# Top-k threshold search kept as a positive trial value across ScalarE, GpSimd and VectorE, with two reorderings in the step schedule

A Trainium2 kernel in raw Bass, reviewed for correctness before it was run.

## The reference

~~~python
import numpy as np
import jax
import jax.numpy as jnp
def _softmax(x, axis=-1):
    return jax.nn.softmax(x, axis=axis)
def _gelu(x):
    return jax.nn.gelu(x, approximate=True)
def _silu(x):
    return jax.nn.silu(x)
def _sigmoid(x):
    return jax.nn.sigmoid(x)
def _layernorm(x, axis=-1, eps=1e-05):
    m = jnp.mean(x, axis=axis, keepdims=True)
    v = jnp.var(x, axis=axis, keepdims=True)
    return (x - m) / jnp.sqrt(v + eps)
def _scatter_add(tgt, idx, src, axis=0):
    return tgt.at[idx].add(src)
def _segment_sum(src, seg, n):
    return jax.ops.segment_sum(src, seg, n)
kernel_name = 'mk_xattn_ffn_d1_seqx_r8_baec4b'
def setup_inputs(seed: int=0):
    np.random.seed(seed)
    _w = jnp.asarray
    def _rec_inputs():
        import jax
        import jax.numpy as jnp
        _rk = jax.random.key(seed)
        x = -0.0002928 + 1 * jax.random.normal(jax.random.fold_in(_rk, 1), (4, 256, 128), jnp.float32)
        _lenS = 256 - jax.random.randint(jax.random.fold_in(_rk, 7), (4,), 0, max(1, 256 // 4) + 1, jnp.int32)
        _lenS2 = 1601 - jax.random.randint(jax.random.fold_in(_rk, 8), (4,), 0, max(1, 1601 // 4) + 1, jnp.int32)
        _ctx_1024P = jax.random.normal(jax.random.fold_in(_rk, 11), (4, 16, 128), jnp.float32)
        _ctx_1024c = jax.random.dirichlet(jax.random.fold_in(_rk, 511), 0.3 * jnp.ones((16,), jnp.float32), (4, 1601))
        _ctx_1024t = jnp.einsum('bsk,bkd->bsd', _ctx_1024c, _ctx_1024P)
        _ctx_1024t = _ctx_1024t * jax.lax.rsqrt(jnp.mean(jnp.square(_ctx_1024t)) + 1e-12) * 0.953939
        ctx_1024 = -1.39393e-06 + 0.999914 * (_ctx_1024t + 0.3 * jax.random.normal(jax.random.fold_in(_rk, 611), (4, 1601, 128), jnp.float32))
        return (x, ctx_1024)
    x, ctx_1024 = _rec_inputs()
    def _L0_xattn_setup():
        import math
        import jax, jax.numpy as jnp
        import numpy as np
        N_HEADS = 16
        TOPK_FACTOR = 0.5
        key = jax.random.key(seed)
        ks = jax.random.split(key, 11)
        B, L, D = (2, 256, 128)
        s = 0.02
        return {'q': jax.random.normal(ks[0], (B, L, D), jnp.float32), 'k': jax.random.normal(ks[1], (B, L, D), jnp.float32), 'v': jax.random.normal(ks[2], (B, L, D), jnp.float32), 'Wq': jax.random.normal(ks[3], (D, D), jnp.float32) * s, 'bq': jnp.zeros((D,), jnp.float32), 'Wk': jax.random.normal(ks[4], (D, D), jnp.float32) * s, 'bk': jnp.zeros((D,), jnp.float32), 'Wv': jax.random.normal(ks[5], (D, D), jnp.float32) * s, 'bv': jnp.zeros((D,), jnp.float32), 'Wo': jax.random.normal(ks[6], (D, D), jnp.float32) * s, 'bo': jnp.zeros((D,), jnp.float32)}
    _L0_xattn_all = _L0_xattn_setup()
    _L0_xattn_in = {k: v for k, v in _L0_xattn_all.items() if k in ('Wq', 'bq', 'Wk', 'bk', 'Wv', 'bv', 'Wo', 'bo')}
    del _L0_xattn_all
    def _L0_ffn_setup():
        import jax, jax.numpy as jnp
        import numpy as np
        LN_EPS = 1e-12
        key = jax.random.key(seed)
        ks = jax.random.split(key, 8)
        B, S, H, I, E = (4, 256, 128, 512, 8)
        sH = 1.0 / np.sqrt(H)
        sI = 1.0 / np.sqrt(I)
        return {'hidden_states': jax.random.normal(ks[0], (B, S, H), dtype=jnp.float32), 'Wr': jax.random.uniform(ks[1], (E, H), jnp.float32, -sH, sH), 'W1': jax.random.uniform(ks[2], (E, H, I), jnp.float32, -sH, sH), 'b1': jax.random.uniform(ks[3], (E, I), jnp.float32, -sH, sH), 'Wo': jax.random.uniform(ks[4], (I, H), jnp.float32, -sI, sI), 'bo': jax.random.uniform(ks[5], (H,), jnp.float32, -sI, sI), 'gamma': jnp.ones((H,), jnp.float32), 'beta': jnp.zeros((H,), jnp.float32)}
    _L0_ffn_all = _L0_ffn_setup()
    _L0_ffn_in = {k: v for k, v in _L0_ffn_all.items() if k in ('Wr', 'W1', 'b1', 'Wo', 'bo', 'gamma', 'beta')}
    del _L0_ffn_all
    return {'x': x, 'ctx_1024': ctx_1024, 'L0_xattn_Wq': _L0_xattn_in['Wq'], 'L0_xattn_bq': _L0_xattn_in['bq'], 'L0_xattn_Wk': _L0_xattn_in['Wk'], 'L0_xattn_bk': _L0_xattn_in['bk'], 'L0_xattn_Wv': _L0_xattn_in['Wv'], 'L0_xattn_bv': _L0_xattn_in['bv'], 'L0_xattn_Wo': _L0_xattn_in['Wo'], 'L0_xattn_bo': _L0_xattn_in['bo'], 'L0_ffn_Wr': _L0_ffn_in['Wr'], 'L0_ffn_W1': _L0_ffn_in['W1'], 'L0_ffn_b1': _L0_ffn_in['b1'], 'L0_ffn_Wo': _L0_ffn_in['Wo'], 'L0_ffn_bo': _L0_ffn_in['bo'], 'L0_ffn_gamma': _L0_ffn_in['gamma'], 'L0_ffn_beta': _L0_ffn_in['beta']}
def reference(x, ctx_1024, L0_xattn_Wq, L0_xattn_bq, L0_xattn_Wk, L0_xattn_bk, L0_xattn_Wv, L0_xattn_bv, L0_xattn_Wo, L0_xattn_bo, L0_ffn_Wr, L0_ffn_W1, L0_ffn_b1, L0_ffn_Wo, L0_ffn_bo, L0_ffn_gamma, L0_ffn_beta):
    import jax
    import jax.numpy as jnp
    def _L0_xattn_ref(q, k, v, Wq, bq, Wk, bk, Wv, bv, Wo, bo):
        import math
        import jax, jax.numpy as jnp
        import numpy as np
        N_HEADS = 16
        TOPK_FACTOR = 0.5
        B, Lq, D = q.shape
        Lk = k.shape[1]
        H = N_HEADS
        d_k = D // H
        Q = (q @ Wq.T + bq).reshape(B, Lq, H, d_k).transpose(0, 2, 1, 3)
        K = (k @ Wk.T + bk).reshape(B, Lk, H, d_k).transpose(0, 2, 1, 3)
        V = (v @ Wv.T + bv).reshape(B, Lk, H, d_k).transpose(0, 2, 1, 3)
        scores = jnp.einsum('bhqd,bhkd->bhqk', Q, K) / math.sqrt(d_k)
        topk = max(1, int(TOPK_FACTOR * Lk))
        topk_scores, topk_idx = jax.lax.top_k(scores, topk)
        sm = jax.nn.softmax(topk_scores, axis=-1)
        b_idx = jnp.arange(B)[:, None, None, None]
        h_idx = jnp.arange(H)[None, :, None, None]
        q_idx = jnp.arange(Lq)[None, None, :, None]
        attn = jnp.zeros_like(scores).at[b_idx, h_idx, q_idx, topk_idx].set(sm)
        ctx = jnp.einsum('bhqk,bhkd->bhqd', attn, V)
        ctx = ctx.transpose(0, 2, 1, 3).reshape(B, Lq, H * d_k)
        return ctx @ Wo.T + bo
    def _L0_ffn_ref(hidden_states, Wr, W1, b1, Wo, bo, gamma, beta):
        import jax, jax.numpy as jnp
        import numpy as np
        LN_EPS = 1e-12
        B, S, H = hidden_states.shape
        E = Wr.shape[0]
        x = hidden_states.reshape(-1, H)
        router_logits = x @ Wr.T
        expert_idx = jnp.argmax(jax.nn.softmax(router_logits, axis=-1), axis=-1)
        inter = jnp.zeros((x.shape[0], W1.shape[2]), dtype=x.dtype)
        for e in range(E):
            mask = (expert_idx == e)[:, None].astype(x.dtype)
            inter = inter + mask * jax.nn.gelu(x @ W1[e] + b1[e], approximate=False)
        y = inter @ Wo + bo + x
        mu = jnp.mean(y, axis=-1, keepdims=True)
        var = jnp.mean(jnp.square(y - mu), axis=-1, keepdims=True)
        out = (y - mu) * jax.lax.rsqrt(var + LN_EPS) * gamma + beta
        return out.reshape(B, S, H)
    x = x + _L0_xattn_ref(_layernorm(x, axis=-1), ctx_1024, ctx_1024, L0_xattn_Wq, L0_xattn_bq, L0_xattn_Wk, L0_xattn_bk, L0_xattn_Wv, L0_xattn_bv, L0_xattn_Wo, L0_xattn_bo)
    x = x + _L0_ffn_ref(_layernorm(x, axis=-1), L0_ffn_Wr, L0_ffn_W1, L0_ffn_b1, L0_ffn_Wo, L0_ffn_bo, L0_ffn_gamma, L0_ffn_beta)
    return x
_drawn_inputs = setup_inputs
def setup_inputs(seed=0):
    import zlib
    import numpy as np
    out = dict(_drawn_inputs(seed))
    spreads = {'L0_xattn_bq': (0.0, 2.0),
     'L0_xattn_bk': (0.0, 2.0),
     'L0_xattn_bv': (0.0, 0.1),
     'L0_xattn_bo': (0.0, 0.1),
     'L0_ffn_gamma': (1.0, 0.2),
     'L0_ffn_beta': (0.0, 0.1)}
    factors = {'L0_xattn_Wq': 5.948, 'L0_xattn_Wk': 5.331, 'L0_ffn_b1': 6.172, 'L0_ffn_bo': 3.989}
    for name, (base, spread) in spreads.items():
        noise = np.random.default_rng([zlib.crc32(name.encode()), seed]).standard_normal(out[name].shape)
        drawn = base * np.exp(spread * noise) if base else spread * noise
        out[name] = jnp.asarray(drawn.astype(out[name].dtype))
    for name, factor in factors.items():
        out[name] = (out[name] * factor).astype(out[name].dtype)
    return out
~~~

## The kernel before

This version passed the check below.

Parts that the change does not touch are left out, as marked.

~~~python
from contextlib import ExitStack
import numpy as np
import concourse.bass as bass
from concourse import mybir
F32 = mybir.dt.float32
BF16 = mybir.dt.bfloat16
I32 = mybir.dt.int32
ALU = mybir.AluOpType
ACT = mybir.ActivationFunctionType
AX = mybir.AxisListType
P = 128
B, L, D = 4, 256, 128
NK = 1601
H, DH = 16, 8
TOPK = NK // 2
NI, NE = 512, 8
KC = 13
KR = NK - (KC - 1) * P
QT = L // P
G = 2 * QT
NG = B * H * QT // G
NT = B * H * QT
RING = 4
CUT = 1024
PART = DH * 3
NSEG = 8
SEG = NK // NSEG
NV = 24
AIM = 8
LAST_AIM = 9
LEAN = 0.2
SHIFT = 1.0
SLOPE = 1.0 / (2 * NK * 0.4)
STIFF = 600.0
BISECT = 48
BIG = 1e30
LOST = 1024.0
MOST = P * (int(LOST) + 1)
QSCALE = float(1.0 / np.sqrt(DH))
def build(nc, x, ctx, ctxT, WqT, bq, WkT, bk, WvT, bv, WoT, bo, WrT, W1, b1, Wf, bf, gamma, beta,
          ident_in, blocks_in, heads_in, ranks_in, firsts_in, picks_in, out):
    with ExitStack() as es:
        def sb(name, shape, dt=F32):
            return es.enter_context(nc.sbuf_tensor(name, shape, dt))
        def sem(name):
            return es.enter_context(nc.semaphore(name))
        k_parts = nc.dram_tensor("k_parts", [B * H * PART, NK], BF16).ap()
        q_parts = [nc.dram_tensor(f"q_parts{g}", [B * H * PART, L], BF16).ap() for g in range(3)]
        S = sb("S", [P, RING * G * NK])
        y = [sb(f"y{i}", [P, NK]) for i in range(2)]
        E = [sb(f"E{i}", [P, NK]) for i in range(2)]
        signs = sb("signs", [P, G, NK], mybir.dt.int8)
        kst_flat = sb("kst", [P, 4 * NK], BF16)
        kst = kst_flat[:].rearrange("p (a k) -> p a k", a=4)
        qst = sb("qst", [P, 4, L], BF16)
        PT = [sb(f"PT{i}", [P, KC, P]) for i in range(2)]
        V_all = sb("V_all", [P, KC, B * D])
        heads_q = sb("heads_q", [P, NG * G * DH])
        cand = sb("cand", [P, G, NSEG * 8])
        cand2 = sb("cand2", [P, G, NSEG * 8])
        top = sb("top", [P, G, NV])
        hit = sb("hit", [P, G, NV - 1])
        pick = sb("pick", [P, 2 * G, NV - 1])
        sums = sb("sums", [P, 2 * G])
        thr4, nxt = sums[:, 0:G], sums[:, G:2 * G]
        found = sb("found", [P, G])
        c_one4 = sb("c_one4", [P, G])
        trial = sb("trial", [P, G])
        rank = sb("rank", [P, G])
        seg8 = sb("seg8", [P, G])
        bad = sb("bad", [P, G])
        bad2 = sb("bad2", [P, G])
        badf = sb("badf", [1, 1])
        badi = sb("badi", [1, G + 1], I32)
        mx = sb("mx", [P, G, 2])
        shift = sb("shift", [P, NT])
        unit = sb("unit", [P, NT])
        nthr = sb("nthr", [P, NT])
        thr = sb("thr", [P, NT])
        nmax = sb("nmax", [P, NT])
        sgn = sb("sgn", [P, NT])
        fprev = sb("fprev", [P, NT])
        step_c = sb("step_c", [P, NT])
        ratio = sb("ratio", [P, NT])
        Z = sb("Z", [P, NT])
        c_aim = sb("c_aim", [P, G // 2])
        c_one = sb("c_one", [P, G // 2])
        c_stiff = sb("c_stiff", [P, G // 2])
        c_neg = sb("c_neg", [P, G // 2])
        g_wait, a_wait = sb("g_wait", [P, G // 2]), sb("a_wait", [P, 2])
        g_f = sb("g_f", [P, G // 2])
        g_df = sb("g_df", [P, G // 2])
        g_num = sb("g_num", [P, G // 2])
        g_old = sb("g_old", [P, G // 2])
        g_den = sb("g_den", [P, G // 2])
        g_r = sb("g_r", [P, G // 2])
        g_e = sb("g_e", [P, G // 2])
        g_d = sb("g_d", [P, G // 2])
        lo, hi, mid, cnt, keep, w0, w1, w2 = (sb(n, [P, 1]) for n in ("lo", "hi", "mid", "cnt", "keep", "w0", "w1", "w2"))
# ... lines 100 to 109 left out
        ps = es.enter_context(nc.psum_tensor("ps", [P, 8, 512], F32))
# ... lines 111 to 139 left out
        mean = carve(QT * H).rearrange("p (t h) -> p t h", t=QT)
        sig = carve(QT * H).rearrange("p (t h) -> p t h", t=QT)
        stats = carve(QT * 6).rearrange("p (t s) -> p t s", t=QT)
        agg = carve(QT * 2).rearrange("p (t s) -> p t s", t=QT)
        rstd = carve(QT)
        assert used[0] <= RING * G * NK
        T = QT * P
        def carve_from(slot):
# ... lines 148 to 169 left out
        assert used[0] <= 3 * G * NK
        assert NE + (NE + 2) // 3 < KC and NI == 4 * P and B == 4
        def w1_at(e, c):
            return (V_all[:, e, c * P:c * P + P] if c < 3 else
# ... lines 174 to 220 left out
        s_cnt = [sem(f"s_cnt{i}") for i in range(4)]
        s_thr = [sem(f"s_thr{i}") for i in range(4)]
        s_top = sem("s_top")
        s_badr = sem("s_badr")
# ... lines 225 to 262 left out
        NW = 6
        NCONST = 11
        ps_heads = ps[:, 3, P:P + G * DH]
        ps_bad = ps[0:1, 3, 2 * P:2 * P + G]
        CHAIN = [0, 1, 2, 6]
        UP = [0, 0, 4, 0]
# ... lines 269 to 273 left out
        ps_mask = ps[:, 2, 0:T]
        def S_at(slot, k, a=0, n=NK):
            return S[:, bass.ds((slot * G + k) * NK + a, n)]
        def col(t, n=1):
            return bass.ds(t, n)
        def steps(eng, run):
# ... lines 280 to 289 left out
        def _(sp):
# ... lines 291 to 349 left out
            def epilogue_loads(s):
                if s == NG - 1:
                    sp.wait_ge(s_av, NT // B * (B - 1))
                    sp.dma_start(V_all[:, 0:NE, 0:3 * P], W1[:, :, 0:3 * P].rearrange("e d n -> d e n")).then_inc(s_ew, 16)
                    for e in range(0, NE, 3):
# ... lines 355 to 357 left out
                if s == NG:
                    sp.wait_ge(s_p, G * (NG - RING + 1))
                    for b in range(B):
                        sp.dma_start(xb[b].rearrange("p (n d) -> p n d", n=QT),
                                     x[b * T:b * T + T, :].rearrange("(n p) d -> p n d", p=P)).then_inc(s_ex, 16)
                    sp.dma_start(b1s[0:NE, :], b1).then_inc(s_ew, 16)
                    sp.wait_ge(s_sc, 2 * NT)
                    sp.dma_start(picks, picks_in).then_inc(s_epk, 16)
                if s == NG + 1:
                    sp.wait_ge(s_p, G * (NG - RING + 2))
                    sp.dma_start(wfs, Wf.rearrange("(c p) d -> p c d", p=P)).then_inc(s_ew, 16)
            def run(s, on):
# ... lines 370 to 380 left out
        def _(pool):
            for i in range(2):
                pool.memset(cx[i][:, :, D:D + 1], 1.0)
            pool.memset(ones[:], 1.0)
            pool.memset(eps5[:], 1e-5)
            pool.memset(eps12[:], 1e-12)
            pool.memset(c_aim[:], float(NK - 2 * (TOPK - AIM)))
            pool.memset(c_one[:], 1.0)
            pool.memset(c_one4[:], 1.0)
            pool.memset(c_stiff[:], STIFF)
            pool.memset(c_neg[:], -1.0)
            pool.memset(ratio[:], 1.0)
            pool.drain().then_inc(s_cset1, 1)
            pool.memset(kst_flat[:], 0.0)
            pool.memset(qst[:], 0.0)
            pool.drain().then_inc(s_cset, 1)
            def correct(g, r, h):
                c = col(g * G + h * G // 2, G // 2)
                pool.wait_ge(s_cnt[r], G * g + (h + 1) * G // 2)
                pool.tensor_tensor(g_wait[:], c_one[:], c_one[:], ALU.mult)
                pool.tensor_tensor(g_f[:], sgn[:, c], c_aim[:], ALU.add)
                pool.drain()
                if r > 0:
                    pool.tensor_tensor(g_df[:], fprev[:, c], g_f[:], ALU.subtract)
                    pool.tensor_tensor(g_old[:], ratio[:, c], c_stiff[:], ALU.mult)
                    pool.drain()
                    pool.tensor_tensor(g_num[:], step_c[:, c], g_df[:], ALU.mult)
                    pool.tensor_tensor(g_den[:], g_df[:], g_df[:], ALU.mult)
                    pool.drain()
                    pool.tensor_tensor(g_num[:], g_num[:], g_old[:], ALU.add)
                    pool.tensor_tensor(g_den[:], g_den[:], c_stiff[:], ALU.add)
                    pool.drain()
                    pool.tensor_tensor(g_den[:], g_den[:], c_neg[:], ALU.pow)
                    pool.drain()
                    pool.tensor_tensor(g_r[:], g_num[:], g_den[:], ALU.mult)
                    pool.drain()
                    pool.tensor_scalar(g_r[:], g_r[:], 0.4, 2.2, ALU.max, ALU.min)
                    pool.drain()
                    pool.tensor_tensor(g_d[:], g_f[:], g_r[:], ALU.mult)
                else:
                    pool.tensor_tensor(g_d[:], g_f[:], c_one[:], ALU.mult)
                if r < 2:
                    pool.tensor_tensor(fprev[:, c], g_f[:], c_one[:], ALU.mult)
                    if r > 0:
                        pool.tensor_tensor(ratio[:, c], g_r[:], c_one[:], ALU.mult)
                    pool.drain()
                    pool.tensor_tensor(step_c[:, c], g_d[:], c_one[:], ALU.mult)
                else:
                    pool.drain()
                    pool.tensor_scalar(g_num[:], g_d[:], 0.0, 2 * LEAN, ALU.max, ALU.mult)
                    pool.tensor_scalar(g_den[:], g_d[:], 1 - LEAN, 2.0 * (LAST_AIM - AIM), ALU.mult, ALU.add)
                    pool.drain()
                    pool.tensor_tensor(g_d[:], g_num[:], g_den[:], ALU.add)
                    pool.drain()
                pool.tensor_tensor(g_e[:], g_d[:], unit[:, c], ALU.mult)
                pool.drain()
                pool.tensor_tensor(nthr[:, c], nthr[:, c], g_e[:], ALU.subtract).then_inc(s_thr[r + 1], 1)
            def settle(g):
                n = NV - 1
                pool.wait_ge(s_top, g + 1)
                pool.tensor_tensor(hit[:], ranks[:].unsqueeze(1).broadcast_to([P, G, n]),
                                   rank[:].unsqueeze(2).broadcast_to([P, G, n]), ALU.subtract)
                pool.tensor_tensor(bad2[:], top[:, :, 1], trial[:], ALU.subtract)
                pool.drain()
                pool.tensor_scalar(hit[:], hit[:], 0.0, None, ALU.is_equal)
                pool.tensor_scalar(bad2[:], bad2[:], 0.0, None, ALU.is_lt)
                pool.drain()
                pool.tensor_tensor(pick[:, 0:G, :], hit[:], top[:, :, 0:n], ALU.mult)
                pool.tensor_tensor(pick[:, G:2 * G, :], hit[:], top[:, :, 1:n + 1], ALU.mult)
                pool.drain()
                while n > 3:
                    m = (n + 1) // 2
                    pool.tensor_tensor(pick[:, :, 0:n - m], pick[:, :, 0:n - m], pick[:, :, m:n], ALU.add)
                    pool.drain()
                    n = m
                pool.tensor_tensor(pick[:, :, 0], pick[:, :, 0], pick[:, :, 1], ALU.add)
                pool.drain()
                pool.tensor_tensor(sums[:], pick[:, :, 0], pick[:, :, 2], ALU.add)
                pool.drain()
                pool.tensor_tensor(bad[:], seg8[:], thr4, ALU.subtract)
                pool.tensor_scalar(found[:], thr4, 0.0, None, ALU.is_gt)
                pool.tensor_tensor(thr[:, col(g * G, G)], thr4, c_one4[:], ALU.mult)
                pool.tensor_tensor(nxt, nxt, thr4, ALU.subtract)
                pool.drain()
                pool.tensor_scalar(bad[:], bad[:], 0.0, None, ALU.is_lt)
                pool.tensor_scalar(nxt, nxt, 0.0, None, ALU.is_equal)
                pool.drain()
                pool.tensor_tensor(bad[:], bad[:], bad2[:], ALU.mult)
                pool.drain()
                pool.tensor_tensor(bad[:], bad[:], found[:], ALU.mult)
# ... lines 471 to 475 left out
            def run(s, on):
                if on[1]:
                    for h in range(2):
                        correct(s - 1, 0, h)
                if not on[0] and s == NG:
                    pool.wait_ge(s_ex, 16 * B)
                    for h in range(B):
# ... lines 483 to 489 left out
                if on[2]:
                    settle(s - 2)
                if not on[0] and s == NG:
                    pool.wait_ge(s_epk, 16)
                    pool.tensor_copy(picks_b, picks).then_inc(s_epb, 1)
            steps(pool, run)
            pool.wait_ge(s_p, G * (NG - RING + 3))
            for h in range(B):
                pool.wait_ge(s_xn, h + 1)
# ... lines 499 to 503 left out
        def _(act):
            act.wait_ge(s_cset1, 1)
            act.wait_ge(s_w, 16 * NW)
            for b in range(B + 1):
                if b < B:
                    act.wait_ge(s_pst, b + 1)
                    act.activation(rstd, agg[:, :, 1], ACT.Sqrt, bias=eps5[:]).then_inc(s_psd, 1)
                if b > 0:
                    act.wait_ge(s_kr, b)
                    act.activation(kp[(b - 1) % 2][1], kres, ACT.Copy).then_inc(s_k1, 1)
                if b < B:
                    act.wait_ge(s_k, b + 1)
                    if b >= 2:
                        act.wait_ge(s_pout[b % 2], 12 * 16)
                        act.wait_ge(s_kr, b - 1)
                    act.activation(kf[b % 2], psf[:, 0:NK], ACT.Identity, bias=bkc[:])
                    act.activation(kp[b % 2][0], psf[:, 0:NK], ACT.Identity, bias=bkc[:]).then_inc(s_kc, 1)
                if b > 0:
                    act.wait_ge(s_vmc, b)
                    act.activation(sig, var, ACT.Sqrt).then_inc(s_sg, 1)
                if b < B:
                    act.wait_ge(s_pxt, b + 1)
                    act.activation(xnT, ps[:, 6, 0:L], ACT.Copy).then_inc(s_pxc, 1)
            act.wait_ge(s_st0, B)
            def count(g, r, k):
                t = g * G + k
                if r == 0:
                    if k == 0 and (not isinstance(g, int) or g >= 1):
                        act.wait_ge(s_cnt[3], G * g)
                    act.wait_ge(s_ev, 2 * G * g + 2 * k + 2)
                elif k % 2 == 0:
                    act.wait_ge(s_thr[r], 2 * g + k // 2 + 1)
                    act.activation(a_wait[:, k // 2:k // 2 + 1], ones[:], ACT.Copy)
                act.activation(signs[:, k, :], S_at(g % RING, k), ACT.Sign, bias=nthr[:, col(t)],
                               accum_out=sgn[:, col(t)]).then_inc(s_cnt[r], 1)
            def copy_transposed(g, k):
                act.wait_ge(s_t, g * G + k + 1)
                if k >= 2 or not isinstance(g, int) or g >= 1:
                    act.wait_ge(s_av, g * G + k - 1)
                for i in range(3):
                    act.activation(PT[k % 2][:, 4 * i:4 * i + 4, :],
                                   ps[:, 4 + i, :].rearrange("p (c q) -> p c q", c=4), ACT.Copy)
                act.activation(PT[k % 2][0:KR, 12, :], ps[0:KR, 7, 0:P], ACT.Copy).then_inc(s_cb, 1)
            def heads_back(h):
                act.wait_ge(s_hb, h + 1)
                act.activation(ecnT[h], ps_chain(h), ACT.Copy).then_inc(s_hc, 1)
            def deviation(h):
                act.wait_ge(s_st1, h + 1)
                act.activation(estd[h], eag[h][:, :, 1], ACT.Sqrt, bias=eps5[:]).then_inc(s_sd1, 1)
            def normed_T(h):
                act.wait_ge(s_xt, h + 1)
                act.activation(xnT2[h], ps_chain(h), ACT.Copy).then_inc(s_xc, 1)
            def choice_T(h):
                act.wait_ge(s_ot, h + 1)
# ... lines 558 to 563 left out
            def last_deviation(h):
                act.wait_ge(s_st2, h + 1)
                act.activation(estd[h], eag[h][:, :, 1], ACT.Sqrt, bias=eps12[:]).then_inc(s_sd2, 1)
            def early_parts(s, k):
                for b in range(B - 1):
# ... lines 569 to 573 left out
                        normed_T(b)
                    if (s, k) == (NG + 1, 0):
                        choice_T(b)
                if (s, k) == (NG + 3, 0):
                    gelu(0)
            def run(s, on):
                for k in range(G):
                    if on[1]:
                        count(s - 1, k, 0)
                        count(s - 1, k, 1)
                    if on[3]:
                        t = (s - 3) * G + k
                        if k == 0:
                            act.wait_ge(s_sel, s - 2)
                        if k >= 2 or not isinstance(s, int) or s > 3:
                            act.wait_ge(s_t, t - 1)
                        act.activation(E[k % 2][:], S_at((s - 3) % RING, k), ACT.Exp,
                                       bias=nmax[:, col(t)]).then_inc(s_exp, 1)
                    if k in (1, 2) and on[3]:
                        copy_transposed(s - 3, k - 1)
                    if k == 0 and on[4]:
                        copy_transposed(s - 4, G - 1)
                    if on[1]:
                        count(s - 1, k, 2)
                        count(s - 1, k, 3)
                    if k == 3 and on[3]:
                        copy_transposed(s - 3, 2)
                    if not on[0]:
                        early_parts(s, k)
            steps(act, run)
            heads_back(3)
            deviation(3)
            last_deviation(0)
            normed_T(3)
            choice_T(3)
            for b in range(1, B):
                gelu(b)
                last_deviation(b)
        @block.tensor
        def _(pe):
            pe.wait_ge(s_w, 16 * NW)
            def values(b, first, last, done):
                if first == 0:
                    pe.wait_ge(s_pin[b % 2], 64 * (b // 2 + 1))
                    if b > 0:
                        pe.wait_ge(s_vbc, b)
# ... lines 620 to 700 left out
            def head(g, k):
                t = g * G + k
                pe.wait_ge(s_cb, t + 1)
                if k == 0 and (not isinstance(g, int) or g >= 1):
                    pe.wait_ge(s_ao, g)
                for c in range(KC):
# ... lines 707 to 730 left out
            def heads_back(h):
                pe.wait_ge(s_hn, h + 1)
                if h == 3:
                    pe.wait_ge(s_cb, NT)
                for t in range(QT):
                    mm = pe.transpose(ps_chain(h)[:, t * P:t * P + P], ecn[h][:, t * P:t * P + P], ident[:])
# ... lines 737 to 767 left out
            def up(h, e):
                if e == 0:
# ... lines 770 to 773 left out
                    if h == 2:
                        pe.wait_ge(s_cb, NT)
                    if h == 3:
                        pe.wait_ge(s_gl, 2 * NI // P)
# ... lines 778 to 783 left out
                for c in range(NI // P):
                    mm = pe.matmul(ps_up(h, c), w1_at(e, c), xm[e % 2][:, 0:T],
                                   start=False, stop=(e == NE - 1 and c % 2 == 1))
                mm.then_inc(s_xu, 1)
            def down(h):
                pe.wait_ge(s_gl, NI // P * (h + 1))
                if h == 0:
                    pe.wait_ge(s_cb, NT)
                else:
                    pe.wait_ge(s_st2, h)
# ... lines 794 to 798 left out
            def early_parts(s, k):
# ... lines 800 to 808 left out
                if (s, k) == (NG + 1, 0):
                    for b in range(B - 1):
                        choice_T(b)
                if s == NG + 1 and k > 0:
                    up(0, k - 1)
                if s == NG + 2:
# ... lines 815 to 818 left out
            def run(s, on):
                for k in range(G):
                    if on[0] and k < G - 1:
                        scores(s, k + 1)
                    if on[5] and k == G - 1:
                        scores(s + 1, 0)
                    if k == 2 and on[0] and not on[5]:
                        pe.wait_ge(s_ev, 2 * NT - 2)
                    if k == 0 and not on[0] and on[3]:
                        pe.wait_ge(s_bad, s - 2)
                    if k < 2 and on[4]:
                        head(s - 4, k + 2)
                    if k == 2 and on[3]:
                        head(s - 3, 0)
                        head(s - 3, 1)
                    if k == 3 and on[2]:
                        if on[0] and not on[5]:
                            pe.wait_ge(s_ev, 2 * NT)
                        marks(s - 2)
                    if on[3]:
# ... lines 839 to 863 left out
        def _(dve):
# ... lines 865 to 873 left out
            def norm_x(b):
# ... lines 875 to 877 left out
                for t in range(QT):
                    ins = dve.tensor_scalar(xn[:, t, :], xin[b % 2][:, t, :], agg[:, t, 0:1], rstd[:, t:t + 1],
                                            ALU.subtract, ALU.mult)
                ins.then_inc(s_pxn, 1)
            def copy_values(b, first, last, ready, done):
# ... lines 883 to 891 left out
            def copy_moments_by_k(b):
                dve.wait_ge(s_mk2, b + 1)
                dve.tensor_copy(t1, ps[:, 7, 0:D])
                dve.tensor_copy(krow[0:1, :], ps[0:1, 7, D:2 * D])
                dve.tensor_scalar(nkrow[0:1, :], ps[0:1, 7, D:2 * D], -1.0, None, ALU.mult)
                dve.tensor_tensor(kb, ps[:, 7, 2 * D:2 * D + 1], bkc[:], ALU.add)
                dve.drain()
                dve.tensor_scalar(mb, heads1[:], kb, None, ALU.mult).then_inc(s_mk2c, 1)
            def mask_covariance(b):
                dve.wait_ge(s_cv, b + 1)
                dve.tensor_tensor(cov, ps[:, 7, 0:D], blocks, ALU.mult).then_inc(s_cvc, 1)
            def copy_spread(b):
                dve.wait_ge(s_z, b + 1)
                dve.tensor_tensor(zq, ps[:, 6, 0:L], qf[b % 2], ALU.mult).then_inc(s_zc, 1)
            def copy_variance(b):
                dve.wait_ge(s_vm, b + 1)
                st = ps[:, 7, 0:QT * 32].rearrange("p (t s) -> p t s", t=QT)
                dve.tensor_copy(mean, st[:, :, H:2 * H])
                dve.tensor_scalar(var, st[:, :, 0:H], 0.0, None, ALU.max).then_inc(s_vmc, 1)
            def search_starts(b):
                dve.wait_ge(s_sg, b + 1)
                c = bass.ds(b * H * QT, H * QT)
                by_t = lambda arr: arr[:, c].rearrange("p (h t) -> p t h", t=QT)
                dve.tensor_scalar(by_t(unit), sig, SLOPE, None, ALU.mult)
                dve.tensor_scalar(by_t(nthr), sig, -SHIFT, None, ALU.mult)
                dve.scalar_tensor_tensor(by_t(shift), sig, SHIFT, mean, ALU.mult, ALU.subtract).then_inc(s_st0, 1)
            def key_residual(b, i):
                if i == 0:
                    dve.wait_ge(s_kc, b + 1)
                    dve.tensor_tensor(kres, kf[b % 2], kp[b % 2][0], ALU.subtract).then_inc(s_kr, 1)
                else:
                    dve.wait_ge(s_k1, b + 1)
                    dve.tensor_tensor(kp[b % 2][2], kres, kp[b % 2][1], ALU.subtract).then_inc(s_kp, 1)
            def query_parts(b):
                dve.wait_ge(s_m, b + 1)
                dve.tensor_scalar(gram, ps[:, 7, 0:D + 1], 1.0 / NK, None, ALU.mult).then_inc(s_mc, 1)
                dve.wait_ge(s_q, b + 1)
                if b >= 2:
                    dve.wait_ge(s_pout[b % 2], 12 * 16)
                q, (q0, q1, q2) = qf[b % 2], qp[b % 2]
                dve.tensor_scalar(q, ps[:, 6, 0:L], bqc[:], QSCALE, ALU.add, ALU.mult)
                dve.drain()
                dve.tensor_copy(q0, q)
                dve.drain()
                dve.tensor_tensor(qres, q, q0, ALU.subtract)
                dve.drain()
                dve.tensor_copy(q1, qres)
                dve.drain()
                dve.tensor_tensor(q2, qres, q1, ALU.subtract).then_inc(s_qp, 1)
            for b in range(B + 1):
                if b < B:
# ... lines 943 to 951 left out
                if b > 0:
                    mask_covariance(b - 1)
                if b < B:
                    norm_x(b)
                if b > 0:
                    key_residual(b - 1, 1)
                    copy_spread(b - 1)
                if b < B:
                    copy_values(b, 8, KC, s_vb, s_vbc)
                if b > 0:
                    copy_variance(b - 1)
                if b < B:
                    query_parts(b)
                if b > 0:
                    search_starts(b - 1)
            for i in range(2):
                dve.wait_ge(s_pout[i], 12 * 16 * (B // 2))
            def select(g, k):
                t = g * G + k
                dve.wait_ge(s_cnt[3], t + 1)
                if k % 2 == 0:
                    dve.tensor_scalar(trial[:, k:k + 2], nthr[:, col(g * G + k, 2)], -1.0, None, ALU.mult)
                    dve.drain()
                sc = S_at(g % RING, k)
                dve.scalar_tensor_tensor(y[k % 2][:], sc, trial[:, k:k + 1], sc, ALU.is_le, ALU.mult)
                dve.drain()
            def candidates(k):
                for i in range(NSEG):
                    e = (i + 1) * SEG if i < NSEG - 1 else NK
                    dve.max(cand[:, k, 8 * i:8 * i + 8], y[k % 2][:, i * SEG:e])
            def order(g):
                dve.drain()
                for i in range(3):
                    src = cand if i == 0 else cand2
                    for k in range(G):
                        dve.max(top[:, k, 8 * i:8 * i + 8], src[:, k, :])
                    if i == 0:
                        dve.tensor_scalar(rank[:], sgn[:, col(g * G, G)], -0.5, TOPK - NK / 2 + 0.25, ALU.mult, ALU.add)
                        dve.tensor_reduce(seg8[:], cand[:, :, 7:8 * NSEG:8], AX.X, ALU.max)
                    if i < 2:
                        dve.drain()
                        for k in range(G):
                            dve.match_replace(cand2[:, k, :], top[:, k, 8 * i:8 * i + 8], src[:, k, :], 0.0)
                        if i == 0:
                            dve.tensor_scalar(rank[:], rank[:], 2.0 ** 23, -2.0 ** 23, ALU.add, ALU.add)
                        dve.drain()
                dve.drain().then_inc(s_top, 1)
            def bisect(g, k):
                t = g * G + k
                sc = S_at(g % RING, k)
                top_s = nmax[:, col(t)]
                dve.tensor_scalar(y[0][:], sc, 1.0, None, ALU.mult, ALU.min, accum_out=lo[:])
                dve.tensor_scalar(mid[:], top_s, -1.0, None, ALU.mult)
                dve.drain()
                dve.tensor_tensor(hi[:], mid[:], lo[:], ALU.subtract)
                dve.tensor_tensor(w0[:], mid[:], top_s, ALU.max)
                dve.drain()
                dve.tensor_tensor(hi[:], hi[:], mid[:], ALU.add)
# ... lines 1010 to 1012 left out
                with dve.Fori(0, BISECT):
                    dve.tensor_tensor(mid[:], lo[:], hi[:], ALU.add)
                    dve.drain()
                    dve.tensor_scalar(mid[:], mid[:], 0.5, None, ALU.mult)
                    dve.drain()
                    dve.tensor_scalar(y[0][:], sc, mid[:], None, ALU.is_ge, ALU.add, accum_out=cnt[:])
                    dve.drain()
                    dve.tensor_scalar(keep[:], cnt[:], TOPK - 0.5, None, ALU.is_ge)
                    dve.drain()
                    dve.tensor_scalar(w0[:], keep[:], 1.0, BIG, ALU.subtract, ALU.mult)
                    dve.tensor_tensor(w1[:], keep[:], mid[:], ALU.mult)
                    dve.drain()
                    dve.tensor_tensor(w0[:], w0[:], w1[:], ALU.add)
                    dve.tensor_tensor(w2[:], mid[:], w1[:], ALU.subtract)
                    dve.drain()
                    dve.tensor_tensor(lo[:], lo[:], w0[:], ALU.max)
# ... lines 1029 to 1032 left out
            def break_tie(g, k, above, under):
                t = g * G + k
                sc = S_at(g % RING, k)
                dve.tensor_scalar(y[0][:], sc, hi[:], None, above, ALU.add, accum_out=cnt[:])
                dve.drain()
                dve.tensor_scalar(keep[:], cnt[:], -1.0, float(TOPK), ALU.mult, ALU.add)
                dve.tensor_scalar(y[0][:], sc, lo[:], 0.5, ALU.is_ge, ALU.mult)
                dve.drain()
                dve.scalar_tensor_tensor(y[0][:], sc, hi[:], y[0][:], under, ALU.mult)
                dve.drain()
                dve.tensor_tensor_scan(y[0][:], y[0][:], y[0][:], 0.0, ALU.add, ALU.add)
                dve.drain()
                dve.tensor_scalar(y[0][:], y[0][:], keep[:], -BIG, ALU.is_gt, ALU.mult)
                dve.drain()
                dve.scalar_tensor_tensor(y[0][:], sc, hi[:], y[0][:], under, ALU.mult)
                dve.drain()
                dve.tensor_tensor(sc, sc, y[0][:], ALU.add)
                dve.tensor_copy(thr[:, col(t)], lo[:])
                dve.drain()
            def heads_out(g):
# ... lines 1053 to 1081 left out
            def norm(h):
# ... lines 1083 to 1085 left out
                for t in range(QT):
                    q = slice(t * P, t * P + P)
                    ins = dve.tensor_scalar(xn2[h][:, q], x1[h][:, q], eag[h][:, t, 0:1], estd[h][:, t:t + 1],
                                            ALU.subtract, ALU.mult)
                ins.then_inc(s_xn, 1)
            def choose(h):
# ... lines 1092 to 1115 left out
            def finish(h):
# ... lines 1117 to 1119 left out
                for t in range(QT):
                    q = slice(t * P, t * P + P)
                    dve.tensor_scalar(ey[h][:, q], ey[h][:, q], eag[h][:, t, 0:1], estd[h][:, t:t + 1],
                                      ALU.subtract, ALU.mult)
                dve.drain()
                dve.tensor_tensor(by_tile(ey[h]), by_tile(ey[h]), gab[:].unsqueeze(1).broadcast_to([P, QT, D]), ALU.mult)
                dve.drain()
                dve.tensor_tensor(ey[h], ey[h], x1b[h], ALU.add).then_inc(s_fin, 1)
            def early_parts(s, k):
                for b in range(B - 1):
# ... lines 1130 to 1135 left out
                    if (s, k) == (NG + 1, 0):
                        choose(b)
                if s == NG + 1 and k > 0:
                    tokens(0, k - 1)
                if s == NG + 2:
                    tokens(0, 3 + k)
                if (s, k) == (NG + 3, 0):
                    tokens(0, 7)
            def run(s, on):
                for k in range(G):
                    if on[0]:
                        t = s * G + k
                        for piece in range(2):
                            a, n = (0, CUT) if piece == 0 else (CUT, NK - CUT)
                            dve.wait_ge(s_sc, 2 * t + piece + 1)
                            if piece == 1 and (on[4] or on[3] and k == 3):
                                dve.wait_ge(s_av, (s - 3) * G + (2 if k == 3 else k - 2))
                            if piece == 1 and k == 2 and on[4]:
                                heads_out(s - 4)
                            dve.tensor_scalar(S_at(s % RING, k, a, n), psf[:, a:a + n], shift[:, col(t)], None,
                                              ALU.add, ALU.max, accum_out=mx[:, k, piece:piece + 1]
                                              ).then_inc(s_ev, 1)
                    if k == 2 and on[4] and not on[0]:
                        heads_out(s - 4)
                    if on[2]:
                        if k == 0:
                            select(s - 2, 0)
                        if k == 2:
                            select(s - 2, 3)
                            candidates(3)
                            order(s - 2)
                    if on[3]:
                        g = s - 3
                        dve.wait_ge(s_exp, g * G + k + 1)
                        e = E[k % 2][:]
                        dve.scalar_tensor_tensor(e, S_at(g % RING, k), thr[:, col(g * G + k)], e,
                                                 ALU.is_ge, ALU.mult,
                                                 accum_out=Z[:, col(g * G + k)]).then_inc(s_p, 1)
                    if on[2]:
                        if k == 0:
                            candidates(0)
                            select(s - 2, 1)
                            candidates(1)
                        if k == 1:
                            select(s - 2, 2)
                            candidates(2)
                    if not on[0]:
                        early_parts(s, k)
                if on[0]:
                    dve.drain()
                    dve.tensor_tensor(nmax[:, col(s * G, G)], mx[:, :, 0], mx[:, :, 1], ALU.max)
                    dve.drain()
                    dve.tensor_scalar(nmax[:, col(s * G, G)], nmax[:, col(s * G, G)], -1.0, None, ALU.mult)
                if on[2]:
                    g = s - 2
                    dve.wait_ge(s_badc, g + 1)
                    dve.tensor_copy(badi[:, 0:G], ps_bad)
                    dve.tensor_reduce(badf[:], ps_bad, AX.X, ALU.add).then_inc(s_bad, 1)
                    dve.drain()
                    dve.tensor_copy(badi[:, G:G + 1], badf[:])
                    dve.drain()
                    rows = dve.value_load(badi[0:1, G:G + 1], min_val=0, max_val=G * MOST)
                    with dve.If(rows > 0):
                        with dve.Fori(0, G) as k:
# ... lines 1200 to 1203 left out
                            with dve.Else():
                                with dve.If(mine > 0):
                                    dve.tensor_copy(lo[:], thr[:, col(g * G + k)])
                                    dve.tensor_copy(hi[:], thr[:, col(g * G + k)])
                                    dve.drain()
                                    break_tie(g, k, ALU.is_gt, ALU.is_le)
                    dve.drain().then_inc(s_sel, 1)
            steps(dve, run)
# ... lines 1212 to 1234 left out
def kernel(**inputs):
# ... lines 1236 to 1240 left out
    arrays = {
# ... lines 1242 to 1251 left out
        "ident": np.eye(P, dtype=np.float32),
        "blocks": (head_of[:, None] == head_of[None, :]).astype(np.float32),
        "heads": (head_of[:, None] == np.arange(H)[None, :]).astype(np.float32),
        "ranks": np.tile(np.arange(1, NV, dtype=np.float32), (P, 1)),
        "firsts": np.tile(np.arange(NE, 0, -1, dtype=np.float32), (P, 1)),
# ... lines 1257 to 1259 left out
    for name in arrays:
        arrays[name] = np.ascontiguousarray(arrays[name])
        args.append(nc.dram_tensor(f"in_{name}", arrays[name].shape, F32, kind="ExternalInput").ap())
    args.append(nc.dram_tensor("out", (B * L, D), F32, kind="ExternalOutput").ap())
# ... lines 1264 to 1267 left out
~~~

## The change

The search used to hold the negated threshold in `nthr`, and VectorE negated it into a small `trial` buffer before each selection. The new version holds the threshold itself in a per-row-tile `trial` of NT columns and lets ScalarE count with `scale=-1.0`, so VectorE loses a small operation and a drain for every pair of tiles. Two schedule moves go with it. The last transposed copy of a group now follows the round-0 counts, and `candidates(1)` moves into the next slot, ahead of the probability masking.

~~~diff
--- before.py
+++ after.py
@@ -64,9 +64,8 @@
         sums = sb("sums", [P, 2 * G])
         thr4, nxt = sums[:, 0:G], sums[:, G:2 * G]
         found = sb("found", [P, G])
         c_one4 = sb("c_one4", [P, G])
-        trial = sb("trial", [P, G])
         rank = sb("rank", [P, G])
         seg8 = sb("seg8", [P, G])
         bad = sb("bad", [P, G])
         bad2 = sb("bad2", [P, G])
@@ -74,9 +73,9 @@
         badi = sb("badi", [1, G + 1], I32)
         mx = sb("mx", [P, G, 2])
         shift = sb("shift", [P, NT])
         unit = sb("unit", [P, NT])
-        nthr = sb("nthr", [P, NT])
+        trial = sb("trial", [P, NT])
         thr = sb("thr", [P, NT])
         nmax = sb("nmax", [P, NT])
         sgn = sb("sgn", [P, NT])
         fprev = sb("fprev", [P, NT])
@@ -397,9 +396,9 @@
             def correct(g, r, h):
                 c = col(g * G + h * G // 2, G // 2)
                 pool.wait_ge(s_cnt[r], G * g + (h + 1) * G // 2)
                 pool.tensor_tensor(g_wait[:], c_one[:], c_one[:], ALU.mult)
-                pool.tensor_tensor(g_f[:], sgn[:, c], c_aim[:], ALU.add)
+                pool.tensor_tensor(g_f[:], c_aim[:], sgn[:, c], ALU.subtract)
                 pool.drain()
                 if r > 0:
                     pool.tensor_tensor(g_df[:], fprev[:, c], g_f[:], ALU.subtract)
                     pool.tensor_tensor(g_old[:], ratio[:, c], c_stiff[:], ALU.mult)
@@ -433,15 +432,15 @@
                     pool.tensor_tensor(g_d[:], g_num[:], g_den[:], ALU.add)
                     pool.drain()
                 pool.tensor_tensor(g_e[:], g_d[:], unit[:, c], ALU.mult)
                 pool.drain()
-                pool.tensor_tensor(nthr[:, c], nthr[:, c], g_e[:], ALU.subtract).then_inc(s_thr[r + 1], 1)
+                pool.tensor_tensor(trial[:, c], trial[:, c], g_e[:], ALU.add).then_inc(s_thr[r + 1], 1)
             def settle(g):
                 n = NV - 1
                 pool.wait_ge(s_top, g + 1)
                 pool.tensor_tensor(hit[:], ranks[:].unsqueeze(1).broadcast_to([P, G, n]),
                                    rank[:].unsqueeze(2).broadcast_to([P, G, n]), ALU.subtract)
-                pool.tensor_tensor(bad2[:], top[:, :, 1], trial[:], ALU.subtract)
+                pool.tensor_tensor(bad2[:], top[:, :, 1], trial[:, col(g * G, G)], ALU.subtract)
                 pool.drain()
                 pool.tensor_scalar(hit[:], hit[:], 0.0, None, ALU.is_equal)
                 pool.tensor_scalar(bad2[:], bad2[:], 0.0, None, ALU.is_lt)
                 pool.drain()
@@ -533,9 +532,9 @@
                     act.wait_ge(s_ev, 2 * G * g + 2 * k + 2)
                 elif k % 2 == 0:
                     act.wait_ge(s_thr[r], 2 * g + k // 2 + 1)
                     act.activation(a_wait[:, k // 2:k // 2 + 1], ones[:], ACT.Copy)
-                act.activation(signs[:, k, :], S_at(g % RING, k), ACT.Sign, bias=nthr[:, col(t)],
+                act.activation(signs[:, k, :], S_at(g % RING, k), ACT.Sign, bias=trial[:, col(t)], scale=-1.0,
                                accum_out=sgn[:, col(t)]).then_inc(s_cnt[r], 1)
             def copy_transposed(g, k):
                 act.wait_ge(s_t, g * G + k + 1)
                 if k >= 2 or not isinstance(g, int) or g >= 1:
@@ -590,13 +589,13 @@
                         act.activation(E[k % 2][:], S_at((s - 3) % RING, k), ACT.Exp,
                                        bias=nmax[:, col(t)]).then_inc(s_exp, 1)
                     if k in (1, 2) and on[3]:
                         copy_transposed(s - 3, k - 1)
-                    if k == 0 and on[4]:
-                        copy_transposed(s - 4, G - 1)
                     if on[1]:
                         count(s - 1, k, 2)
                         count(s - 1, k, 3)
+                    if k == 0 and on[4]:
+                        copy_transposed(s - 4, G - 1)
                     if k == 3 and on[3]:
                         copy_transposed(s - 3, 2)
                     if not on[0]:
                         early_parts(s, k)
@@ -912,9 +911,9 @@
                 dve.wait_ge(s_sg, b + 1)
                 c = bass.ds(b * H * QT, H * QT)
                 by_t = lambda arr: arr[:, c].rearrange("p (h t) -> p t h", t=QT)
                 dve.tensor_scalar(by_t(unit), sig, SLOPE, None, ALU.mult)
-                dve.tensor_scalar(by_t(nthr), sig, -SHIFT, None, ALU.mult)
+                dve.tensor_scalar(by_t(trial), sig, SHIFT, None, ALU.mult)
                 dve.scalar_tensor_tensor(by_t(shift), sig, SHIFT, mean, ALU.mult, ALU.subtract).then_inc(s_st0, 1)
             def key_residual(b, i):
                 if i == 0:
                     dve.wait_ge(s_kc, b + 1)
@@ -968,13 +967,10 @@
                 dve.wait_ge(s_pout[i], 12 * 16 * (B // 2))
             def select(g, k):
                 t = g * G + k
                 dve.wait_ge(s_cnt[3], t + 1)
-                if k % 2 == 0:
-                    dve.tensor_scalar(trial[:, k:k + 2], nthr[:, col(g * G + k, 2)], -1.0, None, ALU.mult)
-                    dve.drain()
                 sc = S_at(g % RING, k)
-                dve.scalar_tensor_tensor(y[k % 2][:], sc, trial[:, k:k + 1], sc, ALU.is_le, ALU.mult)
+                dve.scalar_tensor_tensor(y[k % 2][:], sc, trial[:, col(t)], sc, ALU.is_le, ALU.mult)
                 dve.drain()
             def candidates(k):
                 for i in range(NSEG):
                     e = (i + 1) * SEG if i < NSEG - 1 else NK
@@ -985,9 +981,9 @@
                     src = cand if i == 0 else cand2
                     for k in range(G):
                         dve.max(top[:, k, 8 * i:8 * i + 8], src[:, k, :])
                     if i == 0:
-                        dve.tensor_scalar(rank[:], sgn[:, col(g * G, G)], -0.5, TOPK - NK / 2 + 0.25, ALU.mult, ALU.add)
+                        dve.tensor_scalar(rank[:], sgn[:, col(g * G, G)], 0.5, TOPK - NK / 2 + 0.25, ALU.mult, ALU.add)
                         dve.tensor_reduce(seg8[:], cand[:, :, 7:8 * NSEG:8], AX.X, ALU.max)
                     if i < 2:
                         dve.drain()
                         for k in range(G):
@@ -1159,8 +1155,10 @@
                         heads_out(s - 4)
                     if on[2]:
                         if k == 0:
                             select(s - 2, 0)
+                        if k == 1:
+                            candidates(1)
                         if k == 2:
                             select(s - 2, 3)
                             candidates(3)
                             order(s - 2)
@@ -1174,9 +1172,8 @@
                     if on[2]:
                         if k == 0:
                             candidates(0)
                             select(s - 2, 1)
-                            candidates(1)
                         if k == 1:
                             select(s - 2, 2)
                             candidates(2)
                     if not on[0]:
~~~

## The check

The check is the build for the chip, then a run in the instruction-level simulator with its race detector on. The run must end, and the outputs must be finite and agree with the reference within bounds. The ways it can end:

A. it passes
B. a data race: two accesses to the same memory (SBUF, PSUM or DRAM) that nothing orders, a PSUM bank conflict among them
C. a semaphore race: a wait that different increments can meet, or an increment or clear that is not ordered with a wait and can change what the wait sees
D. deadlock or hang: instructions wait on each other for ever, whether the build finds the cycle, the simulator stops, or the run times out
E. NaN or inf turns up in an output or on the way
F. wrong values: finite, but they differ from the reference by more than the check allows
G. a read of memory that was never written or still holds another tile's data, or an access out of bounds
H. the build refuses the kernel: no space, an operand or instruction that the hardware rules do not allow, or a check of the builder such as low-precision accumulation
I. the chip stops the program with an error

## The review, before the run

**Signs.**
- The old count was sign(S − thr); the new one is sign(trial − S), so `sgn` is exactly negated. Zero stays zero, and the fused multiply-add by −1 adds no rounding.
- `g_f` was `sgn + c_aim` and is now `c_aim - sgn`, the same number. `g_df`, `step_c` and `ratio` are built from `g_f` and need no change.
- `nthr - g_e` becomes `trial + g_e`, and the start `-SHIFT*sig` becomes `SHIFT*sig`. Both are exact negations.
- `rank` changes its factor from −0.5 to 0.5.
- `select` compares with `is_le` against the same value as before, and `bad2` does too. No shown user of `sgn` or `nthr` is left unconverted.

**`trial`: writers and readers.**
- VectorE writes all 128 columns in `search_starts` (4 batches of 32). ScalarE waits on `s_st0` for all of them.
- GpSimd updates two columns in `correct` after `s_cnt[r]` covers both counts that read them, so the write-after-read is closed. The increment of `s_thr[r + 1]` sits on the writing instruction.
- ScalarE's next round waits for `2 * g + k // 2 + 1`.
- `select(g, k)` waits for `s_cnt[3] >= t + 1`. That count follows the `s_thr[3]` wait for its half, so the chain GpSimd → ScalarE → VectorE is complete. The old read of `nthr` used the same chain.
- `settle` reads its four columns after `s_top`, which follows the selections. Each group has its own columns, so work on group s−1 cannot overwrite what `settle(s - 2)` reads.

**The removed drain in `select`.** It published the VectorE write of `trial`, which no longer exists. It could also have protected `y`:
- y[0] is read by `candidates(0)`, then `select(1)` drains, then `select(2)` overwrites it.
- y[1] is read by `candidates(1)`, then `select(2)` drains, then `select(3)` overwrites it.
- Between groups, `order` and the drain before `s_sel` separate the uses.
- S of group s−2 was written two steps earlier, with end-of-step drains since.

**`candidates(1)` moved.** y[1] is now live from the end of slot 0 to slot 1. The evacuation between them does not write `y`. `bisect` and `break_tie` use only y[0] and run at the end of the step. `order` still starts with a drain after all four candidate sets. At s = NG and NG + 1, `early_parts(s, 0)` now falls inside that interval. The shown epilogue code writes no `y`, and its scratch appears to be carved from freed S slots.

**`copy_transposed(s - 4, 3)` moved.** It now sits behind `count(s-1, 0, 2)` and `count(s-1, 0, 3)`, which need at most `s_ev >= 2*G*s`.
- VectorE finishes those evacuations in step s−1. The last of them waits for `s_av >= (s-4)*G + 2`, heads 0 and 1 only, so it does not need the moved copy.
- In step s, VectorE's slot 2 waits for `s_av >= (s-3)*G`, which does need the copy. By then the two counts depend only on finished work, so no cycle closes.
- PT[1] is protected by `s_av >= (s-4)*G + 2`. Head 3 reads it after `s_cb`. The next copy into PT[0] comes later in ScalarE order.
- Once `on[1]` is false there are no counts, and the old order returns.
- No increment count changes. The only ScalarE signals that move ahead of this copy are two on `s_cnt[0]`. They feed `correct`, whose result comes back to ScalarE through `s_thr`.

**Shapes and space.** `trial[:, col(g * G, G)]` is [P, G], matching `top[:, :, 1]`. A [P, 1] pointer with a run-time offset is already used for `thr`. The buffers' own size falls by 16 bytes per partition. ScalarE accepts an immediate scale with a pointer bias, as the Trainium skill's page "ScalarE: Activation LUTs" states.

**Least trusted place.** The longer life of y[1] across `early_parts(s, 0)` in the closing steps, because the bodies of `choose` and its neighbours are not fully shown.

Chances: A 91%, B 3%, C 0.5%, D 2%, E 0.5%, F 1.5%, G 0.5%, H 0.8%, I 0.2%.

Forecast: A

## The result

The version passed the check.

## Which parts matter

Each of these was run through the same check:

- the change without its part at lines 68 to 78 (from `trial = sb("trial", [P, G])`) of the kernel before: was refused by the build ("IndexError: For AP AP { tensor: Py(0x7f8b0853b100), offset: Int(0), ap: BoxedI64Pairs([[4, 128], [1, 4]]), const_val: None, runtime_checks: RuntimeChecks(None), dep_tracking_offset: None }, index DynSlice(start=4, size=2, step=1), with start_max=4, for dimension 1 is out of range [0, 4). This range may be overly conservative - you can refine it with nc.s_assert_within/ge/le() /   line 495, in _: steps(pool, run) /   line 283, in steps: run(s, stages(s))")

## Why

The version passed, so the run had no race, no hang, and outputs within the bounds.

**Signs.** Take G = 4, NK = 1601, TOPK = 800, AIM = 8.
- `c_aim` is 1601 − 2·792 = 17. With 792 scores above the threshold, 809 below and no ties, the old `sgn` was −17 and the new one is +17.
- `pool.tensor_tensor(g_f[:], c_aim[:], sgn[:, c], ALU.subtract)` gives 0, as the old sum did.
- The new `rank` is 0.5·17 + 800 − 800.5 + 0.25 = 8.25, which rounds to 8.
- Had the factor stayed −0.5, the value would be −8.75 and round to −9. No entry of `ranks` (1 to 23) matches that, so `thr4` would be 0 for the row. What the left-out fallback would then do was not run.
- Had the start kept `-SHIFT`, or the update kept `ALU.subtract`, the search would start on the wrong side or step away from the target (not run).

**Width of `trial`.** Each group now owns four of the NT columns, so GpSimd's updates for group s−1 do not touch the columns that `settle(s - 2)` reads. The run with the old declarations decides that the wide buffer is needed. `trial` was then 4 columns wide, and the build refused `start=4, size=2`. That is `col(g * G + h * G // 2, G // 2)` in `correct` with g = 1 and h = 0, the first half past group 0.

**Order on `trial`.** GpSimd writes two columns after `s_cnt[r]` covers both counts that read them. ScalarE's next round waits for `s_thr[r]`, and `select` waits for `dve.wait_ge(s_cnt[3], t + 1)`. The removed drain published a VectorE write that no longer exists.

**Reuse of `y`.** `candidates(1)` now reads y[1] in slot 1. `select(3)` writes y[1] in slot 2, after the drain that ends `select(2)`. `candidates(0)` reads y[0] before `select(1)`, whose drain precedes `select(2)`'s write. Placing `candidates(1)` after `select(s - 2, 3)` would have read tile 3's scores as tile 1's (not run).

**The moved copy.** In ScalarE order the round-0 counts of tiles 2 and 3 now stand before `copy_transposed(s - 4, G - 1)`.
- The later count needs `s_ev` ≥ 8(s−1) + 8 = 8s, all raised by VectorE by the end of its slot 3 in step s−1.
- The slot-3 evacuation there waits for `s_av` ≥ 4(s−4) + 2, which are heads 0 and 1 of group s−4. Their copies stand in ScalarE's step s−1.
- VectorE's first `s_av` wait for head 3, and so for the moved copy, is at slot 2 of step s (`s_av` ≥ 4(s−3)). Its slot-1 masking already waits for an `Exp` that stands behind the copy in ScalarE order. Both come after those evacuations in its own order, so the lines shown close no cycle.

**Not settled.** Neither schedule move was run without the other or without the sign change, and no timing is shown. Ordering inside left-out lines, such as the transposes into PSUM and parts of the epilogue, rests on the pass alone.

## On a chip

The simulator pass does not show that the chip's `Sign` with `scale=-1.0` and a pointer bias counts identically to the old form. The Trainium skill's page "ScalarE: Activation LUTs" reports the affine step as one singly rounded fused multiply-add on trn2, which makes an exact negation expected. Nothing shown is a chip run of this kernel, and any speed gained by the two moves is not measured.

## The review in hindsight

The review forecast A and was right. The steps that decided it were following the negation through every user of `sgn` and the threshold, and comparing `s_ev >= 2*G*s` with the `s_av` counts to show that the moved copy closes no cycle. It also asked what else the removed drain in `select` could protect, and closed both `y` buffers by a later drain.

Its remaining doubt, y[1] living across `early_parts(s, 0)`, was fairly marked, since parts of that code are left out above. It argued the sign of `rank` only in words; one worked value, such as 8.25 rounding to 8, would have closed that point more firmly. No wrong step is evident.

## What to carry to other kernels

When a stored value changes sign, convert the start, the update, the reader's scale and every number derived from it, then work one concrete value through to the final index. When a small per-group buffer is merged into one that spans all groups, check the width against the largest index: here the old width of 4 was refused at start 4. When a drain is removed, list every buffer it could have separated and find the drain or semaphore that still does so; the Trainium skill's page "VectorE: DVE Perf Modes" reports that a VectorE operation can read stale data from the one just before it when no semaphore stands between them.
